# A change to a kernel

A Trainium2 kernel in raw Bass. Each change is traced through the code before it is run; then its result is given, and at the end why.

## The inputs

From the reference program:

~~~python
kernel_name = 'mk_audio_tower_d2_tok_audfeat2048_r4_244dca'
~~~

The reference program's inputs, by name, type and shape:

~~~text
x: float32 [64, 375, 1]
L0_tok_W: float32 [512, 128]
L0_tok_b: float32 [512]
L0_attn_Wq: float32 [512, 512]
L0_attn_Wk: float32 [512, 512]
L0_attn_Wv: float32 [512, 512]
L0_attn_Wp: float32 [512, 512]
L0_ffn_router_w: float32 [512, 16]
L0_ffn_gate_w: float32 [16, 512, 192]
L0_ffn_up_w: float32 [16, 512, 192]
L0_ffn_down_w: float32 [16, 192, 512]
L1_attn_Wq: float32 [512, 512]
L1_attn_Wk: float32 [512, 128]
L1_attn_Wv: float32 [512, 128]
L1_attn_Wo: float32 [512, 512]
L1_ffn_SU_ug: float32 [512]
L1_ffn_SU_dp: float32 [2048]
L1_ffn_Wscale_ug: float32 [4096]
L1_ffn_Wscale_dp: float32 [512]
L1_ffn_W_up: float32 [2048, 512]
L1_ffn_W_gate: float32 [2048, 512]
L1_ffn_W_down: float32 [512, 2048]
~~~

## The kernel

This version passes the check below. Parts that the changes do not touch are left out, as marked.

~~~python
from contextlib import ExitStack
import concourse.bass as bass
from concourse import mybir
F32, F32R, BF16 = mybir.dt.float32, mybir.dt.float32r, mybir.dt.bfloat16
I8, I16 = mybir.dt.int8, mybir.dt.int16
ALU = mybir.AluOpType
ACT = mybir.ActivationFunctionType
AX = mybir.AxisListType.X
P = 128
TILES = 2
TOK = TILES * P
T = 4
C = 512
KC = C // P
HALF = P // 2
H, D = 16, 32
KV = 4
GRP = H // KV
QKV1 = C + 2 * KV * D
E, F = 16, 192
# ... lines 21 to 23 left out
UNITS = 3 * E // 2
# ... lines 25 to 37 left out
    def mark(self, ins, tile=None):
        ins.then_inc(self.sem, 1)
        self.n += 1
        self.of = [self.n if tile in (None, t) else n for t, n in enumerate(self.of)]
    def settle(self, tile=None):
        self.eng.wait_ge(self.sem, self.n if tile is None else self.of[tile])
def tower(nc, patches, tok_w, tok_b, att_w, router, moe_gu, moe_dn, l1_w, vec_cols, ws_dp, ffn_w,
          down_w, consts, out):
    with ExitStack() as ctx:
        def sb(name, shape, dt=F32, scope=ctx):
            return scope.enter_context(nc.sbuf_tensor(f"s_{name}", shape, dt))
        def sem(name):
            return ctx.enter_context(nc.semaphore(name))
        bank = [ctx.enter_context(nc.psum_tensor(f"bank{i}", [P, 512], F32)) for i in range(8)]
        with ExitStack() as raw_scope:
            ffn_raw = sb("ffn_raw", [P, FC * FCH], F32, raw_scope)
        moe_raw = sb("moe_raw", [P, MOE_F32])
        with ExitStack() as tail_scope:
            prod0 = sb("prod0", [P, TILES, T, C], F32, tail_scope)
            sides = [sb(f"side{n}", [P, KC, C], BF16, tail_scope) for n in range(3)]
        with ExitStack() as tail_scope:
            w1_hi = sb("w1_hi", [P, KC, QKV1], F32R, tail_scope)
            w1_lo = sb("w1_lo", [P, KC, QKV1], F32R, tail_scope)
        sb("tail", [P, FC * FCH - MOE_F32])
        big_raw = sb("big_raw", [P, 4 * KC * C])
        with ExitStack() as raw_scope:
# ... lines 64 to 69 stand in the diff
        bias_row = sb("bias_row", [1, C])
        seen01 = sb("seen01", [P, 2])
        swap_f = sb("swap_f", [P, P])
        wsdp = sb("wsdp", [P, C])
        con = sb("con", [P, K_REP])
        ident = con[:, K_ID:K_ID + P]
        rev = sb("rev", [P, E])
        xt_hi = sb("xt_hi", [P, KC, TOK], F32R)
        xt_lo = sb("xt_lo", [P, KC, TOK], F32R)
# ... lines 79 to 81 left out
        rw_hi = sb("rw_hi", [P, KC, E], F32R)
# ... lines 83 to 85 left out
        sudp_c, wsu_c, wsg_c = (cols[:, KC + n * FC:KC + (n + 1) * FC] for n in range(3))
        stats = sb("stats", [P, TILES, 6])
        mv = sb("mv", [P, TILES, 2])
        vare = sb("vare", [P, TILES])
# ... lines 90 to 95 stand in the diff
        ld_gu = [sem(f"ld_gu{s}") for s in range(4)]
        ld_dn = [sem(f"ld_dn{s}") for s in range(2)]
        ld_l1, ld_down = sem("ld_l1"), sem("ld_down")
        ld_ffn = [sem(f"ld_ffn{g}") for g in range(4)]
# ... lines 100 to 105 left out
        q16_ready, k16_ready, v16_ready, g_ready = sem("q16_ready"), sem("k16_ready"), sem("v16_ready"), sem("g_ready")
# ... lines 107 to 109 left out
        tern_done, seen_ready, qk_done = sem("tern_done"), sem("seen_ready"), sem("qk_done")
# ... lines 111 to 118 left out
        guh_ready, gu_ready, dnh_ready, dn_ready = sem("guh_ready"), sem("gu_ready"), sem("dnh_ready"), sem("dn_ready")
        resth_ready, rest_ready = sem("resth_ready"), sem("rest_ready")
        gate_done, up_done, cb_done = sem("gate_done"), sem("up_done"), sem("cb_done")
        dn_done, fold_done = sem("dn_done"), sem("fold_done")
        silu_done, mul_done, h_raw, h_hi, h_ready = sem("silu_done"), sem("mul_done"), sem("h_raw"), sem("h_hi"), sem("h_ready")
        w1h_ready, w1_ready = sem("w1h_ready"), sem("w1_ready")
# ... lines 125 to 133 left out
        h_ready0, rw_hi_ready = sem("h_ready0"), sem("rw_hi_ready")
        o1h_ready, o1_ready = sem("o1h_ready"), sem("o1_ready")
        XT_BANK = (1, 2, 1, 2, 1)
        WARM, GAP, FILL = (18, 24), 20, 7
        UP_HALF = 0.5 + 2.0 ** -24
        A, B, L, M = {}, {}, {}, {}
        with ExitStack() as s:
# ... lines 141 to 144 left out
            with ExitStack() as s2:
                A["patches"] = sb("patches", [P, TOK], F32, s2)
                A["tok_w"] = sb("tok_w", [P, C], F32, s2)
                A["tern_p"] = sb("tern_p", [P, KC, C], F32R, s2)
                A["side"] = [sb(f"side{j}", [P, KC, C], BF16, s2) for j in range(3, 5)]
# ... lines 150 to 153 left out
                A["xn"] = sb("xn0", [P, TILES, C], F32, s2)
                A["z"] = sb("z0", [P, TILES, C], F32, s2)
                A["by_pos"] = A["z"][:, 0, 0:TOK]
# ... lines 157 to 166 left out
                A["sc"] = sb("sc0", [P, 4, TILES, T, H], F32, s2)
                A["sh"] = sb("sh0", [P, 6, TILES, H], F32, s2)
            with ExitStack() as s2:
                B["dn_hi"] = sb("dn_hi", [P, 3, C], F32R, s2)
                B["dn_lo"] = sb("dn_lo", [P, 3, C], F32R, s2)
                B["silu"] = [sb(f"silu{j}", [P, TOK], F32, s2) for j in range(2)]
                B["hm"] = [sb(f"hm{j}", [P, TOK], F32, s2) for j in range(4)]
                B["sel"] = sb("sel", [P, E, P // 2], F32R, s2)
                B["fold"] = sb("fold", [P, 2, C], F32, s2)
                B["ht_hi"] = [sb(f"ht_hi{j}", [P, 3, TOK], F32R, s2) for j in range(2)]
                B["ht_lo"] = [sb(f"ht_lo{j}", [P, 3, TOK], F32R, s2) for j in range(2)]
                B["top"] = sb("top", [P, 8, TILES, E], F32, s2)
                B["tops"] = sb("tops", [P, 6, TILES], F32, s2)
# ... lines 180 to 187 stand in the diff
            L["prod"] = sb("prod1", [P, TILES, T, C], F32, s)
            L["sc"] = sb("sc1", [P, 4, TILES, T, H], F32, s)
            L["sh"] = sb("sh1", [P, 3, TILES, H], F32, s)
            M["w_hi"] = [sb(f"f_hi{j}", [P, KC, 2 * P], F32R, s) for j in range(2)]
            M["w_lo"] = [sb(f"f_lo{j}", [P, KC, 2 * P], F32R, s) for j in range(2)]
            M["hads"] = sb("hads", [P, 2, KC, P], F32R, s)
        with ExitStack() as s:
            M["silu"] = [sb(f"fs{j}", [P, TOK], F32, s) for j in range(2)]
            M["h"] = [sb(f"fh{j}", [P, TOK], F32, s) for j in range(2)]
            M["h_hi"] = [sb(f"fhh{j}", [P, TOK], F32R, s) for j in range(4)]
            M["h_lo"] = [sb(f"fhl{j}", [P, TOK], F32R, s) for j in range(4)]
            M["a"] = sb("fa", [P, 2, TOK], F32, s)
            M["u"] = sb("u", [P, 4, TOK], F32, s)
            M["u_hi"] = [sb(f"u_hi{j}", [P, 4, TOK], F32R, s) for j in range(2)]
            with ExitStack() as s2:
                M["xn"] = sb("xn3", [P, TILES, C], F32, s2)
            M["u_lo"] = [sb(f"u_lo{j}", [P, 4, TOK], F32R, s) for j in range(2)]
            M["xf_hi"] = sb("xf_hi", [P, KC, TOK], F32R, s)
            M["xf_lo"] = sb("xf_lo", [P, KC, TOK], F32R, s)
        B["xn"] = prod0[:, 0, 0:TILES, :]
        att_raw = [big_raw[:, m * KC * C:(m + 1) * KC * C].rearrange("p (k n) -> p k n", k=KC) for m in range(4)]
        down_raw = big_raw[:, :].rearrange("p (f n) -> p f n", f=FC)
        qkv1_raw = l1_raw[:, 0:KC * QKV1].rearrange("p (k n) -> p k n", k=KC)
        o1_raw = l1_raw[:, KC * QKV1:].rearrange("p (k n) -> p k n", k=KC)
# ... lines 212 to 218 left out
        def side_of(m, n):
            at = 2 * m + n if m < 3 else n
            if at < 5:
                return (sides + A["side"])[at][:]
# ... lines 223 to 234 left out
        def half_of(ap, i):
            return ap[:, 2 * i:2 * i + 2, :]
# ... lines 237 to 245 left out
        fold16 = key16[:, TILES * T * C:TILES * T * (C + C // 2)].rearrange("p (g d) -> p g d", d=D // 2)
        def heads(ap):
            return ap.rearrange("p (h d) -> p h d", h=H)
        def over_d(ap):
            return ap.unsqueeze(2).to_broadcast([P, H, D])
# ... lines 251 to 253 left out
        def tb(t, n):
            return bank[4 * t + n]
        def gate_bank(n):
            return bank[(1, 2, 3)[n % 3]]
        def up_bank(n):
            return bank[(5, 6, 7)[n % 3]]
        def cb_of(n):
            return (bank[0][:, 0:TOK], bank[0][:, TOK:2 * TOK], bank[4][:, 0:TOK])[n] if n < 3 \
                else up_bank(n)[:, TOK:2 * TOK]
        def tern_bank(k):
            return bank[(0, 4, 2, 6)[k]]
        @block.sync
        def _(sp):
# ... lines 267 to 273 left out
            sp.dma_start(cols[:], vec_cols).then_inc(ld_small, 16)
            sp.dma_start(router_raw[:], router).then_inc(ld_small, 16)
# ... lines 276 to 278 left out
            for n, (ready, moved) in enumerate(((k16_ready, k_swapped), (v16_ready, v_swapped))):
# ... lines 280 to 287 left out
            sp.dma_start(wsdp[:], ws_dp.to_broadcast([P, C])).then_inc(ld_small, 16)
# ... lines 289 to 291 left out
            for p in range(2, PAIRS):
                for e in (2 * p, 2 * p + 1):
                    sp.wait_ge(gu_ready, e - 3)
# ... lines 295 to 298 left out
            sp.wait_ge(gu_ready, E)
# ... lines 300 to 312 left out
        def _(pool):
            def rsqrt(n):
                for t in range(TILES):
                    pool.wait_ge(var_ready, TILES * n + t + 1)
                    pool.tensor_tensor(rstd[:, t:t + 1], vare[:, t:t + 1], neg_half[:], ALU.pow).then_inc(rstd_ready, 1)
            pool.memset(neg_half[:], -0.5).then_inc(pool_con, 1)
            pool.memset(onesf[:], 1.0).then_inc(con_ready, 1)
# ... lines 320 to 324 left out
            pool.tensor_copy(had[:], con[:, K_H:K_H + P]).then_inc(con_ready, 1)
            for j in range(2):
                pool.tensor_copy(swap_f[:, j * HALF:(j + 1) * HALF], ident[:, (1 - j) * HALF:(2 - j) * HALF]
                                 ).then_inc(con_ready, 1)
# ... lines 329 to 334 stand in the diff
            pool.tensor_tensor(rw_lo[:], router_raw[:], rw_hi[:].bitcast(F32), ALU.subtract).then_inc(rw_ready, 1)
            rsqrt(1)
            pool.wait_ge(h_ready0, 2)
            pool.memset(B["ct_hi"][:].bitcast(F32), 0.0).then_inc(ct_clear, 1)
            pool.memset(B["ct_lo"][:].bitcast(F32), 0.0).then_inc(ct_clear, 1)
            rsqrt(2)
            pool.wait_ge(ld_small, 48)
# ... lines 342 to 348 left out
        def _(act):
# ... lines 350 to 358 left out
            def side(m, n):
                act.wait_ge(half_ready, m + 1)
                if m == 3:
                    act.wait_ge(qkv0_done, TILES)
                act.activation(side_of(m, n), att_raw[m], ACT.Sign, bias=A["half"][:, m, n:n + 1]).then_inc(side_done, 1)
            def exp(n, src, dst):
                act.wait_ge(arg_ready, n + 1)
                act.activation(dst, src, ACT.Exp).then_inc(exp_done, 1)
            def xt_high(n):
                t = n % TILES
                act.wait_ge(xnt_done, n + 1)
                act.copy(xt_hi[:, :, t * P:(t + 1) * P], tb(t, XT_BANK[n // 2])[:].rearrange("p (k n) -> p k n", k=KC)
                         ).then_inc(xt_hi_ready, 1)
            def main_high(e):
                act.wait_ge(ld_gu[e % 4], 16 * (e // 4 + 1))
                if e >= 2:
                    act.wait_ge(up_done, unit_of(e - 2) + 1)
                act.copy(B["gu_hi"][e % 2][:], main_of(e)).then_inc(guh_ready, 1)
            def rest_high(e):
                act.wait_ge(ld_gu[e % 4], 16 * (e // 4 + 1))
                if e >= 2:
                    act.wait_ge(up_done, e // 2 * 3)
                act.copy(rest_part("rest_hi", e, 0), rest_of(e, 0))
                act.copy(rest_part("rest_hi", e, 1), rest_of(e, 1)).then_inc(resth_ready, 1)
# ... lines 383 to 400 stand in the diff
            act.copy(A["gx"][:, :, :, 1, :], bank[1][:, 0:2 * TILES * H].rearrange("p (m a h) -> p m a h", m=2, a=TILES)
# ... lines 402 to 414 stand in the diff
                act.wait_ge(ld_dn[p % 2], 16 * (p // 2 + 1))
                if p >= 1:
                    act.wait_ge(dn_done, p)
                act.copy(B["dn_hi"][:], moe_dn_raw(p)).then_inc(dnh_ready, 1)
            def gate_silu(n):
# ... lines 420 to 422 left out
                act.activation(B["silu"][n % 2][:], gate_bank(n)[:, 0:TOK], ACT.Silu).then_inc(silu_done, 1)
            def hidden_high(n):
# ... lines 425 to 428 left out
                act.copy(B["ht_hi"][p % 2][:, part, :], B["hm"][n % 4][:]).then_inc(h_hi, 1)
            def w1_high(k):
                if k == 0:
                    act.wait_ge(ld_l1, 16)
                act.copy(w1_hi[:, k, :], qkv1_raw[:, k, :]).then_inc(w1h_ready, 1)
            xt_high(2)
            xt_high(3)
            act.wait_ge(h_ready0, 2)
            act.copy(B["sel"][:], ident[:, 0:E].unsqueeze(2).to_broadcast([P, E, P // 2])).then_inc(sel_ready, 1)
            exp(1, B["top"][:, 0], B["top"][:, 1])
# ... lines 439 to 446 left out
            act.copy(B["ct_hi"][0:E, :], bank[0][0:E, 0:TOK]).then_inc(cth_ready, 1)
            rest_high(2)
            rest_high(3)
# ... lines 450 to 459 left out
            for p in range(2, PAIRS):
                rest_high(2 * p)
                rest_high(2 * p + 1)
                hidden_high(3 * p - 1)
                gate_silu(3 * p)
                if p + 1 < PAIRS:
                    main_high(2 * p + 2)
# ... lines 467 to 472 stand in the diff
                    main_high(2 * p + 3)
# ... lines 474 to 481 stand in the diff
            def f_high(f):
                if f % 4 == 0:
                    act.wait_ge(ld_ffn[f // 4], 16)
# ... lines 485 to 500 stand in the diff
                act.wait_ge(xf_done, n + 1)
                act.activation(M["xf_hi"][:, 2 * n:2 * n + 2, :], tb(n, 2)[:].rearrange("p (k n) -> p k n", k=2),
                               ACT.Copy, scale=float(C) ** -0.5).then_inc(xfh_ready, 1)
            def wd_high(c):
# ... lines 505 to 508 left out
                act.copy(wd_hi[:, c % 4, :], down_raw[:, c, :]).then_inc(wdh_ready, 1)
            def u_high(g):
                if g >= 2:
                    act.wait_ge(down_done, 4 * (g - 1))
                for i in range(2):
                    act.wait_ge(u_raw, 2 * g + i + 1)
                    act.copy(half_of(M["u_hi"][g % 2], i), half_of(M["u"], i)).then_inc(u_hi, 1)
            for f in range(FC):
                j = f % 2
                act.wait_ge(fg_done, f + 1)
                act.activation(M["silu"][j][:], tb(j, 0)[:, 0:TOK], ACT.Silu, scale=wsg_c[:, f:f + 1]
                               ).then_inc(fsilu, 1)
                if f + 2 < FC:
                    f_high(f + 2)
# ... lines 523 to 527 left out
                act.copy(M["h_hi"][f % 4][:], M["h"][j][:]).then_inc(fh_hi, 1)
                for c in wd_of(f):
                    wd_high(c)
                if f % 4 == 3:
# ... lines 532 to 534 left out
                    act.copy(M["a"][:], tb(0, 3)[:].rearrange("p (i n) -> p i n", i=2)).then_inc(hd_copied, 1)
# ... lines 536 to 541 left out
        def _(pe):
            def transposes(n, src, t):
                pe.wait_ge(xn_ready, n + 1 if n < 6 else n - 1)
                for k in range(KC):
                    last = pe.transpose(tb(t, XT_BANK[n // 2])[:, k * P:(k + 1) * P], src[:, t, k * P:(k + 1) * P], ident)
                last.then_inc(xnt_done, 1)
# ... lines 548 to 561 left out
                return xt_hi[:, k, t * P:(t + 1) * P], xt_lo[:, k, t * P:(t + 1) * P]
            def warm_up(n, spare_bank, count):
                pe.wait_ge(pe_wake, n)
                keep_warm(spare_bank, count)
            def keep_warm(spare_bank, count):
# ... lines 567 to 575 stand in the diff
                pe.matmul(tb(t, 0)[:], A["by_pos"][:, t * P:(t + 1) * P], A["tok_w"][:], start=True, stop=True
                          ).then_inc(emb_done, 1)
            def weight_total(m, dst):
                if m == 2:
                    pe.wait_ge(abs2_done, 1)
                else:
                    pe.wait_ge(abs_done, m + 1 if m < 2 else m)
                pe.matmul(dst, onesf[:], A["asum"][:, m:m + 1], start=True, stop=True).then_inc(tot_done, 1)
# ... lines 584 to 589 left out
                    last.then_inc(qkv0_done, 1)
            def quantised_transposes(t):
                pe.wait_ge(qx_ready, t + 1)
                ps = tb(t, 1)[:].bitcast(BF16)
# ... lines 594 to 605 stand in the diff
            project(0, 0, 1)
            project(0, 1, 1)
            weight_total(2, bank[3][:, 0:1])
            for n in range(2):
                for t in range(TILES):
                    project(1, n, t)
            pe.wait_ge(half_ready, 3)
            for n in range(2):
# ... lines 614 to 619 stand in the diff
            pe.wait_ge(q16_ready, TILES)
            pe.wait_ge(k16_ready, TILES)
            pe.wait_ge(side_done, 8)
            for k in range(KC):
# ... lines 624 to 626 left out
            warm_up(1, bank[3], WARM[0])
            pe.wait_ge(tern_ready, KC)
            for t in range(TILES):
                transposes(t, A["xn"], t)
                keep_warm(bank[3], FILL)
# ... lines 632 to 636 left out
                if t == 0:
                    keep_warm(bank[3], GAP)
            def router_high(t):
                high_products(bank[4][:, t * E:(t + 1) * E], t, lambda k: rw_hi[:, k, :], lambda k: rw_lo[:, k, :])
            def router_low(t):
                return low_products(bank[4][:, t * E:(t + 1) * E], t, lambda k: rw_hi[:, k, :])
            transposes(2, B["xn"], 0)
            keep_warm(bank[3], GAP)
            transposes(3, B["xn"], 1)
# ... lines 646 to 664 left out
            def unit(n, with_combine=True):
                p, part = n // 3, n % 3
                if part < 2:
                    pe.wait_ge(gu_ready, 2 * p + part + 1)
# ... lines 669 to 673 left out
                if n == 0:
                    for up in range(2):
                        for k in range(KC):
                            w_hi, w_lo = half_weights(n, k, up)
                            dst = (up_bank if up else gate_bank)(n)[:, 0:TOK]
# ... lines 679 to 682 left out
                    for up, done in ((0, gate_done), (1, up_done)):
                        for k in range(KC):
                            w_hi, w_lo = half_weights(n, k, up)
                            last = pe.matmul((up_bank if up else gate_bank)(n)[:, 0:TOK], w_hi, xt_lo[:, k, :],
# ... lines 687 to 689 left out
                for up, done in ((0, gate_done), (1, up_done)):
                    dst = (up_bank if up else gate_bank)(n)[:, 0:TOK]
# ... lines 692 to 715 left out
            for t in range(TILES):
                last = pe.transpose(bank[0][0:E, t * P:(t + 1) * P], B["top"][:, 7, t, :], ident)
# ... lines 718 to 726 left out
            for p in range(2, PAIRS):
                unit(3 * p)
                dn(p - 1)
                unit(3 * p + 1)
# ... lines 731 to 744 stand in the diff
                pe.matmul(tb(t, 0)[:, 0:2 * KV * D], swap_f[:], L["kv"][:, t, :], start=True, stop=True
                          ).then_inc(swap1_done, 1)
            def values(t):
                keys = 2 * t + 2
                pe.wait_ge(q1_ready, t + 1)
                for s in range(keys):
                    pe.wait_ge(val_ready, 2 * t + s + 1)
                    for k in range(KC):
                        last = pe.matmul(tb(t, 2)[:, k * P:(k + 1) * P], L["prod"][:, t, s, k * P:(k + 1) * P], ident,
                                         start=(s == 0 and k == 0), stop=(s == keys - 1 and k == KC - 1))
                last.then_inc(xnt_done, 1)
# ... lines 756 to 762 stand in the diff
                low_products(tb(t, 3)[:], t, lambda k: L["o_hi"][:, k, :]).then_inc(proj_done, 1)
            transposes(8, M["xn"], 0)
            keep_warm(bank[0], GAP)
            transposes(9, M["xn"], 1)
            keep_warm(bank[0], FILL)
            def half_transform(x, first):
                for i in range(KC):
                    dst = tb(i // 2, 2)[:, i % 2 * TOK:(i % 2 + 1) * TOK]
                    for k in range(KC):
                        sign = bin(i & k).count("1") % 2
# ... lines 773 to 781 left out
            def ffn_gu(f):
# ... lines 783 to 787 left out
                for n in range(2):
                    for k in range(KC):
                        if f == 0 and n == 0 and k % 2 == 0:
                            pe.wait_ge(xfh_ready, k // 2 + 1)
                        for w in ("w_hi", "w_lo"):
                            pe.matmul(tb(j, n)[:, 0:TOK], M[w][j][:, k, n * P:(n + 1) * P], M["xf_hi"][:, k, :],
                                      start=(w == "w_hi" and k == 0), stop=False)
                for n, done in ((0, fg_done), (1, fu_done)):
                    for k in range(KC):
                        if f == 0 and n == 0 and k % 2 == 0:
                            pe.wait_ge(xf_ready, k // 2 + 1)
                        last = pe.matmul(tb(j, n)[:, 0:TOK], M["w_hi"][j][:, k, n * P:(n + 1) * P], M["xf_lo"][:, k, :],
                                         start=False, stop=(k == KC - 1))
                    last.then_inc(done, 1)
            def rotate(f):
# ... lines 803 to 805 left out
                dst = tb(f % 2, 3)[:, f % 4 // 2 * TOK:(f % 4 // 2 + 1) * TOK]
# ... lines 807 to 834 left out
        def _(dve):
            o = Order(dve, dve_ord)
            def moments(t):
# ... lines 838 to 842 left out
                dve.tensor_scalar(vare[:, t:t + 1], mv[:, t, 1:2], LN_EPS, None, ALU.add).then_inc(var_ready, 1)
            def normalised(n, t, xn):
                dve.wait_ge(rstd_ready, TILES * n + t + 1)
                return dve.tensor_scalar(xn[:, t, :], h[:, t, :], mv[:, t, 0:1], rstd[:, t:t + 1],
                                         ALU.subtract, ALU.mult)
            def rounded(dst, src):
                return dve.tensor_scalar(dst, src, MAGIC, -MAGIC, ALU.add, ALU.add)
            def xt_low(n):
                t = n % TILES
                dve.wait_ge(xt_hi_ready, n + 1)
                dve.tensor_tensor(xt_lo[:, :, t * P:(t + 1) * P],
                                  tb(t, XT_BANK[n // 2])[:].rearrange("p (k n) -> p k n", k=KC),
                                  xt_hi[:, :, t * P:(t + 1) * P].bitcast(F32), ALU.subtract).then_inc(xt_ready, 1)
            def weight_scale(m, src):
                sw = A["sw"][:, m:m + 1]
                dve.wait_ge(tot_done, m + 1)
                o.mark(dve.tensor_scalar(sw, src, 1.0 / (C * C), Q_EPS, ALU.mult, ALU.max))
                o.settle()
                dve.tensor_scalar(A["half"][:, m, 0:1], sw, -UP_HALF, None, ALU.mult)
                dve.tensor_scalar(A["half"][:, m, 1:2], sw, UP_HALF, None, ALU.mult).then_inc(half_ready, 1)
# ... lines 863 to 870 left out
            def embedded(t):
                dve.wait_ge(emb_done, t + 1)
                o.mark(dve.tensor_tensor(h[:, t, :], tb(t, 0)[:], bias[:], ALU.add), t)
            def token_scale(t):
                o.settle(t)
                o.mark(dve.tensor_reduce(am[:, 0, t:t + 1], A["xn"][:, t, :], AX, ALU.max, apply_absolute_value=True), t)
# ... lines 877 to 880 left out
            def token_round(t):
                o.settle(t)
                o.mark(dve.tensor_scalar(z[:, t, :], A["xn"][:, t, :], am[:, 2, t:t + 1], MAGIC, ALU.mult, ALU.add), t)
                o.settle(t)
                dve.tensor_scalar(A["qx"][:, t, :], z[:, t, :], -MAGIC, None, ALU.add).then_inc(qx_ready, 1)
            def transposed_out(t):
                dve.wait_ge(qxt_done, t + 1)
                dve.tensor_copy(A["qxt"][:, t, :, :], tb(t, 1)[:].bitcast(BF16)[:, 0:C].rearrange("p (k n) -> p k n", k=KC)
                                ).then_inc(qxt_ready, 1)
            embedded(0)
            moments(0)
# ... lines 892 to 905 stand in the diff
            def largest(m, t):
                dve.wait_ge(qkv0_done, 2 * m + t + 1)
                o.mark(dve.tensor_reduce(am3[:, m, t, :], heads(tb(t, (0, 2, 3)[m])[:]), AX, ALU.max,
                                         apply_absolute_value=True))
# ... lines 910 to 924 left out
                for t in range(TILES):
                    dve.tensor_tensor(heads(A["qkv"][m][:, t, :]), heads(tb(t, (0, 2, 3)[m])[:]), over_d(f3[:, m, t, :]),
                                      ALU.mult).then_inc(done, 1)
            def key_products(c, keys):
# ... lines 929 to 952 stand in the diff
            def over_keys(ap):
                return ap.rearrange("p t s h -> p t h s")
            def softmax_arg(sc, sh):
                o.settle()
                o.mark(dve.tensor_reduce(sh[:, 0], over_keys(sc[:, 1]), AX, ALU.max))
                o.settle()
                dve.tensor_tensor(sc[:, 2], sc[:, 1], over_s(sh[:, 0]), ALU.subtract).then_inc(arg_ready, 1)
            def sum_values(prod, dst, t):
                o.settle(t)
# ... lines 962 to 976 stand in the diff
                return A["gx"][:, m].rearrange("p a c h -> p (a c) h").unsqueeze(1).to_broadcast([P, TILES, T, H])
            dve.wait_ge(gx_ready, 2)
            o.mark(dve.tensor_tensor(sc[:, 2], sc[:, 0], gx(0), ALU.mult))
            o.settle()
            o.mark(dve.tensor_tensor(sc[:, 1], sc[:, 2], over_s(sh[:, 5]), ALU.mult))
            softmax_arg(sc, sh)
            dve.wait_ge(exp_done, 1)
            o.mark(dve.tensor_reduce(sh[:, 1], over_keys(sc[:, 3]), AX, ALU.add))
            o.mark(dve.tensor_scalar(sc[:, 1], sc[:, 3], 127.0, MAGIC, ALU.mult, ALU.add))
            o.settle()
            o.mark(dve.tensor_scalar(sh[:, 2], sh[:, 1], 127.0, None, ALU.mult))
            o.mark(dve.scalar_tensor_tensor(sc[:, 0], sc[:, 1], -MAGIC, gx(1), ALU.add, ALU.mult))
# ... lines 989 to 991 left out
            o.mark(dve.tensor_tensor(sc[:, 3], sc[:, 0], over_s(sh[:, 3]), ALU.mult))
            o.settle()
            y, prod = A["xn"], prod0
            for t in range(TILES):
                for c, vals in enumerate((v16, A["swapped"][1])):
                    dve.wait_ge(*((v_swapped, 32) if c else (v16_ready, TILES)))
                    w = sc[:, 3, t].rearrange("p (a c) h -> p a c h", c=2)[:, :, c, :].unsqueeze(3).to_broadcast([P, TILES, H, D])
# ... lines 999 to 1004 left out
                a, a8 = am3[:, :, t], k16
# ... lines 1006 to 1019 left out
            for t in range(TILES):
# ... lines 1021 to 1025 left out
                else:
                    normalised(1, 0, B["xn"]).then_inc(xn_ready, 1)
# ... lines 1028 to 1036 left out
                dve.scalar_tensor_tensor(h[:, t, :], q16[:, t, :], m[:, 3], h[:, t, :], ALU.mult, ALU.add
# ... lines 1038 to 1041 left out
            normalised(1, 1, B["xn"]).then_inc(xn_ready, 1)
            xt_low(3)
            def main_low(e):
                dve.wait_ge(guh_ready, e + 1)
                dve.tensor_tensor(B["gu_lo"][e % 2][:], main_of(e), B["gu_hi"][e % 2][:].bitcast(F32), ALU.subtract
                                  ).then_inc(gu_ready, 1)
            def rest_low(p):
                dve.wait_ge(resth_ready, 2 * p + 2)
                for j in range(2):
                    for up in range(2):
                        last = dve.tensor_tensor(rest_part("rest_lo", 2 * p + j, up), rest_of(2 * p + j, up),
                                                 rest_part("rest_hi", 2 * p + j, up).bitcast(F32), ALU.subtract)
                last.then_inc(rest_ready, 1)
            def dn_low(p):
                dve.wait_ge(dnh_ready, p + 1)
                dve.tensor_tensor(B["dn_lo"][:], moe_dn_raw(p), B["dn_hi"][:].bitcast(F32), ALU.subtract
# ... lines 1058 to 1065 left out
            scores = bank[4][:, 0:TILES * E].rearrange("p (t e) -> p t e", t=TILES)
            o.mark(dve.tensor_reduce(tops[:, 0, :], scores, AX, ALU.max))
            o.settle()
            dve.tensor_tensor(top[:, 0], scores, over_e(tops[:, 0, :]), ALU.subtract).then_inc(arg_ready, 1)
# ... lines 1070 to 1078 left out
                o.mark(dve.tensor_reduce(tops[:, 3, :], top[:, 3], AX, ALU.max))
                o.settle()
                o.mark(dve.tensor_tensor(top[:, 4 + n], top[:, 3], over_e(tops[:, 3, :]), ALU.is_equal))
                o.settle()
# ... lines 1083 to 1090 stand in the diff
            o.settle()
            o.mark(dve.reciprocal(tops[:, 5, :], tops[:, 4, :]))
            o.mark(dve.tensor_tensor(top[:, 6], prob, top[:, 5], ALU.mult))
            o.settle()
            dve.tensor_tensor(top[:, 7], top[:, 6], over_e(tops[:, 5, :]), ALU.mult).then_inc(comb_ready, 1)
            def gate_up(n):
                dve.wait_ge(silu_done, n + 1)
                dve.wait_ge(up_done, n + 1)
# ... lines 1099 to 1102 left out
                dve.tensor_tensor(B["hm"][n % 4][:], up_bank(n)[:, 0:TOK], B["silu"][n % 2][:], ALU.mult
# ... lines 1104 to 1109 left out
            def hidden_low(n):
                p, part = n // 3, n % 3
                dve.wait_ge(h_hi, n + 1)
                dve.tensor_tensor(B["ht_lo"][p % 2][:, part, :], B["hm"][n % 4][:],
                                  B["ht_hi"][p % 2][:, part, :].bitcast(F32), ALU.subtract).then_inc(h_ready, 1)
            def w1_low(k):
                dve.wait_ge(w1h_ready, k + 1)
                dve.tensor_tensor(w1_lo[:, k, :], qkv1_raw[:, k, :], w1_hi[:, k, :].bitcast(F32), ALU.subtract
                                  ).then_inc(w1_ready, 1)
# ... lines 1119 to 1121 left out
            def fold_even(g):
# ... lines 1123 to 1126 left out
                o.mark(dve.tensor_tensor(fold, s0, s2, ALU.add))
                o.mark(dve.tensor_tensor(s2, s0, s2, ALU.subtract))
            def fold_odd(g):
                s0, s1, s2, s3 = fold_of(g)
                o.settle()
                o.mark(dve.tensor_tensor(s0, s1, s3, ALU.add))
                o.mark(dve.tensor_tensor(s3, s1, s3, ALU.subtract))
            def fold_sums(g):
                s0, s1, s2, s3 = fold_of(g)
                o.settle()
                o.mark(dve.tensor_tensor(s1, fold, s0, ALU.subtract))
                o.mark(dve.tensor_tensor(s0, fold, s0, ALU.add))
            def fold_rest(g):
                s0, s1, s2, s3 = fold_of(g)
                o.settle()
                o.mark(dve.tensor_tensor(fold, s2, s3, ALU.add))
                o.mark(dve.tensor_tensor(s3, s2, s3, ALU.subtract))
                o.settle()
# ... lines 1145 to 1150 stand in the diff
            dve.wait_ge(cth_ready, 1)
            dve.tensor_tensor(B["ct_lo"][0:E, :], bank[0][0:E, 0:TOK], B["ct_hi"][0:E, :].bitcast(F32), ALU.subtract
                              ).then_inc(ct_ready, 1)
            gate_up(2)
# ... lines 1155 to 1162 left out
            main_low(4)
# ... lines 1164 to 1166 left out
            main_low(5)
# ... lines 1168 to 1172 left out
            for p in range(2, PAIRS):
# ... lines 1174 to 1177 left out
                if p + 1 < PAIRS:
                    main_low(2 * p + 2)
                hidden_low(3 * p)
                fold_piece(p - 1)
                if p == PAIRS - 1:
# ... lines 1183 to 1188 stand in the diff
                if p + 1 < PAIRS:
                    main_low(2 * p + 3)
                hidden_low(3 * p + 1)
                gate_up(3 * p + 2)
                weighted(3 * p + 2)
            hidden_low(UNITS - 1)
            o.settle()
            dve.sem_inc(fold_done, 1)
            for t in range(TILES):
# ... lines 1198 to 1202 left out
                o.mark(dve.tensor_tensor(h[:, t, :], tb(t, 0)[:], h[:, t, :], ALU.add), t)
                if t == 1:
                    normalised(2, 0, L["xn"]).then_inc(xn_ready, 1)
                moments(t)
# ... lines 1207 to 1214 stand in the diff
                                  ).then_inc(fw_ready, 1)
            f_low(0)
            def grouped(ap):
                return ap.rearrange("p (g r d) -> p g r d", g=KV, r=GRP)
            def keys_of(t, s, part):
                kv = tb(s // 2, 0) if s % 2 else L["kv"][:, s // 2]
                return kv[:, part * KV * D:(part + 1) * KV * D].rearrange("p (g d) -> p g d", g=KV) \
                    .unsqueeze(2).to_broadcast([P, KV, GRP, D])
            sc, sh, prod = L["sc"], L["sh"], L["prod"]
            def products(t):
                for s in range(2 * t + 2):
# ... lines 1226 to 1230 left out
                    o.mark(dve.tensor_tensor(grouped(prod[:, t, s, :]), keys_of(t, s, 0), grouped(L["q"][:, t, :]), ALU.mult), t)
            def weights(t):
                n = 2 * t + 2
                o.settle(t)
                o.mark(dve.tensor_reduce(sc[:, 0, t, 0:n], prod[:, t, 0:n].rearrange("p s (h d) -> p s h d", h=H), AX, ALU.add), t)
                o.settle(t)
                own = sc[:, 0, t, n - 1, :]
                o.mark(dve.tensor_scalar(own, own, seen01[:, 0:1], seen01[:, 1:2], ALU.mult, ALU.add), t)
                def by_head(i):
                    return sc[:, i, t, 0:n].rearrange("p s h -> p h s")
# ... lines 1241 to 1245 left out
                dve.tensor_tensor(sc[:, 2, t, 0:n], sc[:, 0, t, 0:n], over_n(sh[:, 0, t]), ALU.subtract).then_inc(arg_ready, 1)
                dve.sem_inc(pe_wake, 1)
                dve.wait_ge(exp_done, 3 + t)
                o.mark(dve.tensor_reduce(sh[:, 1, t], by_head(3), AX, ALU.add), t)
# ... lines 1250 to 1252 left out
                o.mark(dve.tensor_tensor(sc[:, 1, t, 0:n], sc[:, 3, t, 0:n], over_n(sh[:, 2, t]), ALU.mult), t)
                o.settle(t)
            def weighted_values(t):
                for s in range(2 * t + 2):
                    w = sc[:, 1, t, s, :].rearrange("p (g r) -> p g r", g=KV).unsqueeze(3).to_broadcast([P, KV, GRP, D])
# ... lines 1258 to 1266 left out
            def added(t):
                dve.wait_ge(proj_done, 3 + t)
                o.mark(dve.tensor_tensor(h[:, t, :], tb(t, 3)[:], h[:, t, :], ALU.add), t)
# ... lines 1270 to 1273 left out
            normalised(3, 0, M["xn"]).then_inc(xn_ready, 1)
# ... lines 1275 to 1277 left out
            dve.wait_ge(ld_small, 48)
            o.mark(dve.scalar_tensor_tensor(wsu_c, wsu_c, float(I) ** -0.5, sudp_c, ALU.mult, ALU.mult))
            xt_low(8)
            normalised(3, 1, M["xn"]).then_inc(xn_ready, 1)
            xt_low(9)
            for n in range(2):
                dve.wait_ge(xfh_ready, n + 1)
                dve.scalar_tensor_tensor(M["xf_lo"][:, 2 * n:2 * n + 2, :], tb(n, 2)[:].rearrange("p (k n) -> p k n", k=2),
                                         float(C) ** -0.5, M["xf_hi"][:, 2 * n:2 * n + 2, :].bitcast(F32),
                                         ALU.mult, ALU.subtract).then_inc(xf_ready, 1)
            def within_pairs(g):
# ... lines 1289 to 1291 left out
                o.mark(dve.tensor_tensor(half_rotated[:, 0:2], M["a"][:], odd, ALU.add))
                dve.tensor_tensor(half_rotated[:, 2:4], M["a"][:], odd, ALU.subtract).then_inc(hd_read, 1)
            def across_pairs(g):
# ... lines 1295 to 1298 left out
                for i, op in enumerate((ALU.add, ALU.subtract)):
                    dve.tensor_tensor(half_of(M["u"], i), every_other(half_rotated, 0), every_other(half_rotated, 1),
                                      op).then_inc(u_raw, 1)
            def u_low(g):
                for i in range(2):
                    dve.wait_ge(u_hi, 2 * g + i + 1)
                    dve.tensor_tensor(half_of(M["u_lo"][g % 2], i), half_of(M["u"], i),
                                      half_of(M["u_hi"][g % 2], i).bitcast(F32), ALU.subtract).then_inc(u_ready, 1)
            def wd_low(c):
                dve.wait_ge(wdh_ready, c + 1)
                dve.tensor_tensor(wd_lo[:, c % 4, :], down_raw[:, c, :], wd_hi[:, c % 4, :].bitcast(F32),
                                  ALU.subtract).then_inc(wd_ready, 1)
            o.settle()
            for f in range(FC):
# ... lines 1313 to 1315 left out
                dve.scalar_tensor_tensor(M["h"][j][:], tb(j, 1)[:, 0:TOK], wsu_c[:, f:f + 1], M["silu"][j][:],
# ... lines 1317 to 1320 left out
                dve.tensor_tensor(M["h_lo"][f % 4][:], M["h"][j][:], M["h_hi"][f % 4][:].bitcast(F32), ALU.subtract
# ... lines 1322 to 1333 left out
            for t in range(TILES):
# ... lines 1335 to 1338 left out
                dve.tensor_tensor(h[:, t, :], y, h[:, t, :], ALU.add).then_inc(out_ready, 1)
            dve.wait_ge(out_ready, TILES)
def _tables(np):
# ... lines 1342 to 1344 left out
    bits = np.array([[bin(a & b).count("1") for b in range(P)] for a in range(P)])
# ... lines 1346 to 1353 left out
def kernel(**inputs):
# ... lines 1355 to 1363 left out
    arrays = {
        "patches": np.stack([x[:, P // 2 * n:P // 2 * n + P] for n in range(T)], 1).reshape(TOK, P).T,
# ... lines 1366 to 1396 left out
    return r.results[0]["out"].reshape(TOK // T, T, C)
~~~

## The check

Each version is built for the chip and then run in the instruction-level simulator with its race detector on. The run must end, and the outputs must be finite and agree with the reference within bounds. A version can fail by a data race, a semaphore race, a deadlock, NaN or inf, wrong values, a read of memory that it has not written, or a refusal by the build. The simulator fills memory that was never written with NaN and refuses most reads of bytes that still belong to an earlier tile.

## Change 1, to the kernel above

~~~diff
--- before.py
+++ after.py
@@ -64,6 +64,10 @@
             wd_hi = sb("wd_hi", [P, 4, C], F32R, raw_scope)
             wd_lo = sb("wd_lo", [P, 4, C], F32R, raw_scope)
             half_rotated = sb("half_rotated", [P, 4, TOK], F32, raw_scope)
+        with ExitStack() as raw_scope:
+            o1_hi = sb("o1_hi", [P, KC, C], F32R, raw_scope)
+            sb("o1_between", [P, KC * (QKV1 - C)], F32, raw_scope)
+            o1_lo = sb("o1_lo", [P, KC, C], F32R, raw_scope)
         l1_raw = sb("l1_raw", [P, KC * QKV1 + KC * C])
         h = sb("h", [P, TILES, C])
         bias = sb("bias", [P, C])
@@ -90,6 +94,7 @@
         rstd = sb("rstd", [P, TILES])
         router_raw = sb("router_raw", [P, KC, E])
         neg_half = sb("neg_half", [P, 1])
+        spare1 = sb("spare1", [P, 1])
         onesf = sb("onesf", [P, P])
         ld_in, ld_bias, ld_con, ld_small = sem("ld_in"), sem("ld_bias"), sem("ld_con"), sem("ld_small")
         ld_att = [sem(f"ld_att{m}") for m in range(4)]
@@ -180,8 +185,7 @@
                 B["ct_hi"] = sb("ct_hi", [P, TOK], F32R, s2)
                 B["ct_lo"] = sb("ct_lo", [P, TOK], F32R, s2)
         with ExitStack() as s:
-            L["o_hi"] = sb("o1_hi", [P, KC, C], F32R, s)
-            L["o_lo"] = sb("o1_lo", [P, KC, C], F32R, s)
+            L["o_hi"], L["o_lo"] = o1_hi, o1_lo
             L["xn"] = sb("xn2", [P, TILES, C], F32, s)
             L["q"] = sb("q1", [P, TILES, C], F32, s)
             L["kv"] = sb("kv1", [P, TILES, 2 * KV * D], F32, s)
@@ -329,6 +333,8 @@
             pool.wait_ge(k16_ready, TILES)
             for e in range(2):
                 pool.wait_ge(guh_ready, e + 1)
+                if e == 1:
+                    pool.wait_ge(qk_done, 3)
                 pool.tensor_tensor(B["gu_lo"][e][:], main_of(e), B["gu_hi"][e][:].bitcast(F32), ALU.subtract
                                    ).then_inc(gu_ready, 1)
             pool.wait_ge(rw_hi_ready, 1)
@@ -383,18 +389,16 @@
             act.wait_ge(bias_done, 1)
             act.copy(bias[:], bank[7][:]).then_inc(bias_ready, 1)
             abs_sum(0)
-            for n in range(2):
-                side(0, n)
             abs_sum(1)
-            for n in range(2):
-                side(1, n)
+            for m in range(2):
+                for n in range(2):
+                    side(m, n)
             act.wait_ge(qx_ready, 2)
             for n in range(2):
                 side(2, n)
             main_high(0)
             main_high(1)
             abs_sum(3)
-            rest_high(0)
             act.wait_ge(g_ready, 3)
             act.copy(A["gx"][:, :, :, 0, :], A["g3"][:, 1:3]).then_inc(gx_ready, 1)
             act.wait_ge(scl_done, 1)
@@ -402,13 +406,14 @@
                      ).then_inc(gx_ready, 1)
             for n in range(2):
                 side(3, n)
-            rest_high(1)
-            act.wait_ge(ld_small, 32)
-            act.copy(rw_hi[:], router_raw[:]).then_inc(rw_hi_ready, 1)
             for k in range(KC):
                 act.wait_ge(tern_done, k + 1)
                 act.copy(A["tern_p"][:, k, :], tern_bank(k)[:]).then_inc(tern_ready, 1)
             exp(0, A["sc"][:, 2], A["sc"][:, 3])
+            rest_high(0)
+            rest_high(1)
+            act.wait_ge(ld_small, 32)
+            act.copy(rw_hi[:], router_raw[:]).then_inc(rw_hi_ready, 1)
             xt_high(0)
             xt_high(1)
             def dn_high(p):
@@ -467,6 +472,10 @@
                 hidden_high(3 * p)
                 if p < 2 + KC:
                     w1_high(p - 2)
+                else:
+                    act.wait_ge(w1_ready, KC)
+                    i = p - 2 - KC
+                    act.copy(half_of(L["o_hi"], i), half_of(o1_raw, i)).then_inc(o1h_ready, 1)
                 dn_high(p)
                 gate_silu(3 * p + 1)
                 if p + 1 < PAIRS:
@@ -474,8 +483,7 @@
                 hidden_high(3 * p + 1)
                 gate_silu(3 * p + 2)
             hidden_high(UNITS - 1)
-            act.wait_ge(up_done, UNITS)
-            act.copy(L["o_hi"][:], o1_raw).then_inc(o1h_ready, 1)
+            act.activation(spare1[:], neg_half[:], ACT.Exp)
             xt_high(4)
             xt_high(5)
             act.wait_ge(dn_done, PAIRS)
@@ -485,16 +493,23 @@
                 if f >= 2:
                     act.wait_ge(fu_done, f - 1)
                 act.copy(M["w_hi"][f % 2][:], ffn_chunk_raw(f)).then_inc(fwh_ready, 1)
-            for t in range(TILES):
-                f_high(t)
+            def kv_out(t):
                 act.wait_ge(qkv1_done, 2 * t + 1)
                 act.copy(L["kv"][:, t, :], tb(t, 3)[:, 0:2 * KV * D]).then_inc(kv1_ready, 1)
+            def q_out(t):
                 act.wait_ge(qkv1_done, 2 * t + 2)
                 act.activation(L["q"][:, t, :], tb(t, 2)[:], ACT.Copy, scale=float(D) ** -0.5).then_inc(q1_ready, 1)
-            for t in range(TILES):
-                n = 2 * t + 2
-                exp(2 + t, L["sc"][:, 2, t, 0:n], L["sc"][:, 3, t, 0:n])
-                xt_high(6 + t)
+            kv_out(0)
+            f_high(0)
+            q_out(0)
+            kv_out(1)
+            exp(2, L["sc"][:, 2, 0, 0:2], L["sc"][:, 3, 0, 0:2])
+            q_out(1)
+            f_high(1)
+            xt_high(6)
+            exp(3, L["sc"][:, 2, 1, 0:4], L["sc"][:, 3, 1, 0:4])
+            act.activation(spare1[:], neg_half[:], ACT.Silu)
+            xt_high(7)
             xt_high(8)
             xt_high(9)
             for n in range(2):
@@ -567,9 +582,15 @@
                 for _ in range(count):
                     pe.matmul(spare_bank[:, 0:TOK].rearrange("p (i n) -> p i n", i=2), had[:],
                               had[:].unsqueeze(1).to_broadcast([P, 2, P]), start=True, stop=True)
+            def early_warm(count, spare_bank=bank[6]):
+                ones_b = onesf[:].bitcast(BF16)
+                for _ in range(count):
+                    pe.matmul(spare_bank[:, 0:TOK], ones_b[:, 0:P], ones_b[:, 0:TOK], start=True, stop=True)
             pe.wait_ge(con_ready, 1)
+            early_warm(5)
             pe.wait_ge(ld_bias, 16)
             pe.matmul(bank[7][:], onesf[0:1, :], bias_row[:], start=True, stop=True).then_inc(bias_done, 1)
+            early_warm(2)
             pe.wait_ge(ld_tok, 16)
             pe.wait_ge(by_pos_ready, 1)
             for t in range(TILES):
@@ -594,12 +615,16 @@
                 for k in range(KC):
                     last = pe.transpose(ps[:, k * P:(k + 1) * P], A["qx"][:, t, k * P:(k + 1) * P], ident_b[:])
                 last.then_inc(qxt_done, 1)
+            early_warm(26)
             weight_total(0, bank[3][:, 0:1])
+            early_warm(16)
+            weight_total(1, bank[7][:, 0:1])
             pe.wait_ge(con_ready, 6)
             quantised_transposes(0)
-            weight_total(1, bank[7][:, 0:1])
+            early_warm(4)
             pe.wait_ge(qxt_ready, 1)
             project(0, 0, 0)
+            early_warm(8)
             project(0, 1, 0)
             quantised_transposes(1)
             pe.wait_ge(qxt_ready, 2)
@@ -614,6 +639,7 @@
                 for t in range(TILES):
                     project(2, n, t)
             weight_total(3, bank[5][:, 0:1])
+            early_warm(8, bank[1])
             pe.wait_ge(g_ready, 3)
             pe.matmul(bank[1][:, 0:2 * TILES * H], swap_f[:], A["g3"][:, 1:3].rearrange("p m a h -> p (m a h)"),
                       start=True, stop=True).then_inc(scl_done, 1)
@@ -731,14 +757,15 @@
                 unit(3 * p + 2)
             dn(PAIRS - 1)
             warm_up(2, bank[3], WARM[1])
-            for t in range(TILES):
-                transposes(4 + t, L["xn"], t)
-            keep_warm(bank[3], FILL)
+            transposes(4, L["xn"], 0)
+            keep_warm(bank[3], 5)
             pe.wait_ge(w1_ready, KC)
             for t in range(TILES):
                 for dst, a, b in ((tb(t, 3)[:, 0:QKV1 - C], C, QKV1), (tb(t, 2)[:], 0, C)):
                     pe.wait_ge(xt_hi_ready, 5 + t)
                     high_products(dst, t, lambda k: w1_hi[:, k, a:b], lambda k: w1_lo[:, k, a:b])
+                    if (t, a) == (0, C):
+                        transposes(5, L["xn"], 1)
                     pe.wait_ge(xt_ready, 5 + t)
                     low_products(dst, t, lambda k: w1_hi[:, k, a:b]).then_inc(qkv1_done, 1)
                 pe.wait_ge(kv1_ready, t + 1)
@@ -756,7 +783,7 @@
             for t in range(TILES):
                 warm_up(3 + t, bank[1], 3 + 5 * t)
                 values(t)
-                pe.wait_ge(o1_ready, 1)
+                pe.wait_ge(o1_ready, 2)
                 pe.wait_ge(xt_hi_ready, 7 + t)
                 high_products(tb(t, 3)[:], t, lambda k: L["o_hi"][:, k, :], lambda k: L["o_lo"][:, k, :])
                 pe.wait_ge(xt_ready, 7 + t)
@@ -892,14 +919,14 @@
             embedded(1)
             o.mark(normalised(0, 0, A["xn"]), 0)
             moments(1)
+            weight_scale(0, bank[3][:, 0:1])
             token_scale(0)
             token_round(0)
-            weight_scale(0, bank[3][:, 0:1])
+            weight_scale(1, bank[7][:, 0:1])
             o.mark(normalised(0, 1, A["xn"]), 1)
+            transposed_out(0)
             token_scale(1)
-            transposed_out(0)
             token_round(1)
-            weight_scale(1, bank[7][:, 0:1])
             sc, sh = A["sc"], A["sh"]
             am3, g3, f3, c3 = A["am3"], A["g3"], A["f3"], A["c3"]
             q16, k16, v16 = A["qkv"]
@@ -929,24 +956,22 @@
                 dve.tensor_tensor(prod16[:, :, :, c, :], keys[:].unsqueeze(1).to_broadcast([P, TILES, TILES, C]),
                                   q16[:].unsqueeze(2).to_broadcast([P, TILES, TILES, C]), ALU.mult
                                   ).then_inc(qk_done, 1)
-            largest(0, 0)
             transposed_out(1)
             dve.wait_ge(ld_att[2], 16)
             dve.tensor_reduce(A["asum"][:, 2:3], big_raw[:, 2 * KC * C:3 * KC * C], AX, ALU.add, apply_absolute_value=True
                               ).then_inc(abs2_done, 1)
+            largest(0, 0)
+            weight_scale(2, bank[3][:, 0:1])
             largest(0, 1)
-            weight_scale(2, bank[3][:, 0:1])
             head_scales(0)
             head_round(0, q16_ready)
             largest(1, 0)
             largest(1, 1)
             head_scales(1)
             head_round(1, k16_ready)
-            dve.wait_ge(q16_ready, TILES)
-            dve.wait_ge(k16_ready, TILES)
-            key_products(0, k16)
             largest(2, 0)
             largest(2, 1)
+            weight_scale(3, bank[5][:, 0:1])
             head_scales(2)
             head_round(2, v16_ready)
             o.mark(dve.tensor_scalar(sh[:, 5], g3[:, 0], float(D) ** -0.5, None, ALU.mult))
@@ -962,15 +987,17 @@
                 o.mark(dve.tensor_tensor(prod[:, t, 0:2, :], prod[:, t, 0:2, :], prod[:, t, 2:4, :], ALU.add), t)
                 o.settle(t)
                 return dve.tensor_tensor(dst[:, t, :], prod[:, t, 0, :], prod[:, t, 1, :], ALU.add)
-            weight_scale(3, bank[5][:, 0:1])
+            dve.wait_ge(q16_ready, TILES)
+            dve.wait_ge(k16_ready, TILES)
+            key_products(0, k16)
             for n, by in enumerate((0.5, 0.5 / 127.0)):
                 o.mark(dve.tensor_scalar(A["swp"][:, n:n + 1], A["sw"][:, 3:4], by, None, ALU.mult))
             dve.wait_ge(k_swapped, 32)
             key_products(1, A["swapped"][0])
             dve.wait_ge(qk_done, 2)
             two = prod16.rearrange("p t a c (h d) -> p (t a c h) d", h=H)
-            o.mark(dve.tensor_tensor(fold16, two[:, :, 0:D // 2], two[:, :, D // 2:D], ALU.add))
-            o.settle()
+            dve.tensor_tensor(fold16, two[:, :, 0:D // 2], two[:, :, D // 2:D], ALU.add).then_inc(qk_done, 1)
+            dve.wait_ge(qk_done, 3)
             o.mark(dve.tensor_reduce(sc[:, 0].rearrange("p t s h -> p (t s h)"), fold16, AX, ALU.add))
             o.settle()
             def gx(m):
@@ -1083,8 +1110,6 @@
             pick(prob, 0)
             o.mark(dve.scalar_tensor_tensor(top[:, 6], top[:, 4], -2.0, prob, ALU.mult, ALU.add))
             o.settle()
-            dve.wait_ge(gu_ready, 2)
-            main_low(2)
             pick(top[:, 6], 1)
             o.mark(dve.tensor_tensor(tops[:, 4, :], tops[:, 1, :], tops[:, 2, :], ALU.add))
             o.mark(dve.tensor_tensor(top[:, 5], top[:, 4], top[:, 5], ALU.add))
@@ -1145,6 +1170,8 @@
                 o.mark(dve.tensor_copy(s2, fold))
             def fold_piece(g):
                 (fold_even, fold_odd, fold_sums, fold_rest)[g % 4](g)
+            dve.wait_ge(gu_ready, 2)
+            main_low(2)
             gate_up(0)
             gate_up(1)
             main_low(3)
@@ -1183,6 +1210,11 @@
                     fold_piece(p)
                 if p < 2 + KC:
                     w1_low(p - 2)
+                else:
+                    i = p - 2 - KC
+                    dve.wait_ge(o1h_ready, i + 1)
+                    dve.tensor_tensor(half_of(L["o_lo"], i), half_of(o1_raw, i), half_of(L["o_hi"], i).bitcast(F32),
+                                      ALU.subtract).then_inc(o1_ready, 1)
                 dn_low(p)
                 gate_up(3 * p + 1)
                 weighted(3 * p + 1)
@@ -1207,8 +1239,6 @@
             normalised(2, 1, L["xn"]).then_inc(xn_ready, 1)
             xt_low(4)
             xt_low(5)
-            dve.wait_ge(o1h_ready, 1)
-            dve.tensor_tensor(L["o_lo"][:], o1_raw, L["o_hi"][:].bitcast(F32), ALU.subtract).then_inc(o1_ready, 1)
             def f_low(f):
                 dve.wait_ge(fwh_ready, f + 1)
                 dve.tensor_tensor(M["w_lo"][f % 2][:], ffn_chunk_raw(f), M["w_hi"][f % 2][:].bitcast(F32), ALU.subtract
~~~

### Trace

1. Hunks in order.
- o1_hi, filler o1_between and o1_lo enter a closed scope just before l1_raw.
- spare1 [P,1] is added.
- L["o_hi"], L["o_lo"] alias the new tensors, so the L scope loses two [P,KC,C] allocations.
- Pool: wait qk_done 3 before gu_lo[1].
- ACT: side(0) moves after abs_sum(1); rest_high(0/1) and rw_hi move after exp(0).
- ACT: o_hi is copied in halves at p=6,7; a dummy Exp writes spare1.
- ACT: kv_out/q_out/f_high/exp/xt_high are reordered; a dummy Silu is added.
- PE: early_warm into bank 6 (once bank 1); weight_total(1) earlier; transposes(5) inside the first projection; o1_ready wait is 2.
- DVE: weight_scale, largest, transposed_out and key_products are reordered; the fold16 add increments qk_done to 3; main_low(2) is later; o_lo is made in halves; the old o_lo is removed.

2. New o1 placement, in floats per partition. l1_raw is 4*768 + 4*512 = 5120. o1_hi takes 0..2048, o1_between 4*256 = 1024 reaches 3072, o1_lo takes 3072..5120. qkv1_raw is 0..3072 and o1_raw is 3072..5120. So o1_hi lies over qkv1_raw and o1_lo exactly over o1_raw. Does the ACT write at p=6 hit a live qkv1_raw? `act.wait_ge(w1_ready, KC)` needs w1_low(3), the last reader, issued by DVE at p=5. The ACT readers feed those through w1h_ready. This closes.

3. o_lo in place: PAIRS = 8, so i = 0 and 1. ACT reads half i of o1_raw, and `dve.wait_ge(o1h_ready, i + 1)` precedes the in-place subtract, whose input and output elements coincide. PE waits for o1_ready 2, and two increments arrive. wd_hi (0..2048), wd_lo (2048..4096) and half_rotated (4096..5120) later lie over o1_hi/o1_lo. The writers run in the FFN loop behind `act.wait_ge(fg_done, f + 1)`, which PE gives after the projection matmuls; the Trainium skill states that MATMULs complete in program order. Closed.

4. qk_done: two key_products and the fold16 add give 3. Pool waits for 3 before gu_lo[1], and DVE waits for 3 before its reduce. The add waits for DVE's own earlier products and for k_swapped, which needs sp's DMA after k16_ready. Is there a cycle through Pool? Pool's rw_lo and rsqrt(1) come later; DVE before the fold16 add prints no wait on Pool beyond head-round signals, whose lines are left out. ACT's side(2), side(3) and tern_p copies do not wait for gu_ready in the printed lines. No cycle is visible.

5. Early banks. early_warm writes bank 6 on PE before project(…) begins on tb(1,2). PE alone writes there, and the warm-ups at bank 6 precede `project(1, …)`. early_warm(8, bank[1]) comes after the quantised transposes used bank 1; their reader, transposed_out(0), is behind qxt_ready 1, which PE waited for. The ones_b views cover 256 bf16 columns of a 128-float row, in range. Closed. weight_total(1) waits for abs_done 2; ACT does abs_sum(1) without needing side(0). Bank 7 was read by ACT's bias copy, which precedes abs_sum(0) on ACT, so abs_done covers it. Closed.

6. DVE order: weight_scale(1) waits for tot_done 2, now issued by PE before the quantised transposes; it does not need qx_ready. weight_scale(2) waits for tot_done 3, whose PE issue follows project(0,1,1); PE needs side_done from ACT and qxt_ready 2, both signalled before it. weight_scale(3) comes before head_scales(2); tot_done 4 needs abs_sum(3), with no g_ready 3 in front. Closed.

7. Tail PE/ACT: PE's transposes(5) comes after the high products of kv for t=0, which need xt_hi_ready 5 from xt_high(4). xt_high(5) follows on ACT and needs xnt_done 6. low_products needs xt_ready 5 from xt_low(4), issued after normalised(2,1), which does not wait for PE's transpose. No cycle. kv_out(0) and q_out(0) wait for qkv1_done 1 then 2, and f_high(0) between them waits for ld_ffn[0]; PE then needs kv1_ready 1, already given. exp(2) precedes q_out(1); DVE's products(0) needs key 0/1 data from t=0. Closed.

8. Now the shrunken L scope. Both `with ExitStack() as s:` blocks sit at one level, so L and the last M block start at the same base, as the raw_scope overlays also rely on. L after the change:
- xn2 0..1024, q1 ..2048, kv1 ..2560, prod1 (2*4*512) ..6656
- sc1 (512) ..7168, sh1 (96) ..7264
- f_hi0 7264..8288, f_hi1 8288..9312
- f_lo0 9312..10336, f_lo1 10336..11360
- hads 11360..12384

Last block:
- fs 512, fh 1024, fhh 2048, fhl 3072, fa 3584, u 4608, u_hi 6656
- xn3 6656..7680, freed, then u_lo 6656..8704
- xf_hi 8704..9728, xf_lo 9728..10752

Before the change o_hi and o_lo held 4096 floats, so f_hi0 began at 11360, above 10752. That gap is gone.

9. Are the overlapping buffers live together? M["w_hi"], M["w_lo"] and hads serve the FFN, as do xf_hi, xf_lo and u_lo; ffn_gu reads `M[w][j][:, k, …]` with `M["xf_hi"][:, k, :]` for every f. The first damage: f_high(0) fills f_hi0, then `normalised(3, 1, M["xn"])` writes xn3's second half, 7168..7680, over 7264..7680. f_hi0's first 416 floats are wrong before ffn_gu(0). The xf_hi write also covers the tail of f_hi1 and the head of f_lo0.

10. Are the later touches ordered? In loop f=1 ACT calls f_high(3), waiting `act.wait_ge(fu_done, f - 1)` with f=3, so fu_done 2: ffn_gu(0) and (1) are finished. It writes f_hi1, 8288..9312, while ffn_gu(2) reads xf_hi, 8704..9728. ACT's other wait there is fg_done 2, also before ffn_gu(2). ffn_gu(2) needs f=2 weights, not f=3. Nothing orders these accesses. Likewise f_high(2), after fu_done 1, lets f_low(2) write f_lo0 over 9312..10336, parts of xf_hi and xf_lo, while ffn_gu(1) may read them; f_low(2) waits only for fwh_ready 3 in its printed body. f_low's call place in the loop is left out, but f_high(3)'s conflict does not need it.

11. Other new aliases of L against B: hads lies over sel/fold by estimate, and its writer is left out; f_high(0) lies behind dn_done PAIRS and qkv1_done 1.

12. The o1 halves themselves are sound. The fault is the side effect of removing their 4096 floats from the L scope: FFN weight buffers land on xn3, xf_hi, xf_lo and u_lo. Values are already damaged at ffn_gu(0), but that shows only in the output comparison. The unordered ACT write of f_hi1 against PE's xf_hi reads should be reported during the run, so a data race is the likeliest first report, with wrong values behind it.

Verdict before the run: it fails with a data race (chance of passing: 4 in 100).

### Result

The version read memory that it had not written, or went out of bounds.

~~~text
RuntimeError: Attempt to read data for sbuf tensor s_f_hi0 (id: 103) accessed memory that's potentially conflicting with
  - s_xn3 (line 48, 
~~~

## Trying a fix

Steps 8 and 9 found this: s_f_hi0 (id: 103), at 7264..8288, is read after s_xn3, at 6656..7680, claimed bytes; line 48 goes with s_xn3, then the message is cut. The L scope needs its 4096 floats back in front, restoring every later offset.

~~~diff
--- before.py
+++ after.py
@@ -187,4 +187,5 @@
         with ExitStack() as s:
             L["o_hi"], L["o_lo"] = o1_hi, o1_lo
+            sb("o1_gap", [P, 2 * KC * C], F32, s)
             L["xn"] = sb("xn2", [P, TILES, C], F32, s)
             L["q"] = sb("q1", [P, TILES, C], F32, s)
~~~

The filler puts f_hi0 back at 11360, above the last block's end at 10752, so no FFN weight buffer or hads meets xn3, u_lo, xf_hi or xf_lo. Every L offset matches the passing kernel. The scope total returns to its old size, so only spare1 adds space. The remaining risk is a second fault in the reordered engines that the first one hid, notably around left-out buffer aliases in A and B. Chance of passing: 85 in 100.

The patched version passed the check.

The run confirms that the filler `o1_gap` removes the refused read and that no second fault shows in the check; the patched version was not run on a chip. The overlap itself is cured. "needs its 4096 floats back" overstates the least size: 10752 − 7264 = 3488 floats ahead of `f_hi0` clear it. The room that the change freed in the L scope stays unused.

## Why change 1 failed

The deciding rule comes from the check: most reads of bytes that another tensor has since taken are refused, whatever values they hold, and the matmul's read of `f_hi0` is one of them. Before the change, `o_hi` and `o_lo` at the front of the L scope kept `f_hi0` above the last block, though nothing in the printed code states that dependence. By the code, a chip would be harmed too: the first 416 weight floats per partition would be normalised activations (not run).

The trace in hindsight. Steps 8 and 9 found the overlap with the right numbers. Step 12 went wrong: "Values are already damaged at ffn_gu(0), but that shows only in the output comparison." It assumed, without checking, that an overwritten tensor is seen only in its values, although the check states that most such reads are refused.

The order was also in the code. `ffn_gu(0)` precedes both conflicts of step 10: `f_high(3)` waits for `fu_done` 2, and `f_low(2)` follows `f_high(2)`, which waits for `fu_done` 1. The certain bad read at f=0 should have been ranked first.

The overlap behind step 10's race is absent from the patched version, since the filler moves `f_hi1` and `f_lo0` above 10752 as well. Step 11 settled `hads` "by estimate", which closes nothing. Step 4 is false where it says that DVE before the fold16 add "prints no wait on Pool beyond head-round signals": `normalised(0, 0, A["xn"])` waits for `rstd_ready`, which Pool's `rsqrt` raises. The call of `rsqrt(0)` is not printed, so that no cycle runs through it rests on the run that passed.

To carry over. When a buffer enters, leaves or changes size in a scope whose later members are live together with buffers of a scope laid over it, recompute those members' offsets against those buffers. If a tensor's bytes are overwritten through another tensor and then read, expect the refused read before any race that needs a later trip.
